# A change to a kernel

A Trainium2 kernel in raw Bass. Each change is traced through the code before it is run; then its result is given, and at the end why.

## The inputs

From the reference program:

~~~python
kernel_name = 'mk_lm_tower_d4_tok_ids768_r4_a88902'
~~~

The reference program's inputs, by name, type and shape:

~~~text
x: int32 [16, 128]
L0_tok_token_emb_table: float32 [119547, 192]
L0_tok_token_type_emb_table: float32 [2, 192]
L0_tok_full_position_emb_table: float32 [128, 192]
L0_attn_Wq: float32 [192, 192]
L0_attn_bq: float32 [192]
L0_attn_Wk: float32 [192, 192]
L0_attn_bk: float32 [192]
L0_attn_Wv: float32 [192, 192]
L0_attn_bv: float32 [192]
L0_ffn_router_w: float32 [16, 192]
L0_ffn_w1: float32 [192, 3072]
L0_ffn_w2: float32 [3072, 192]
L1_attn_norm_w: float32 [192]
L1_attn_norm_b: float32 [192]
L1_attn_in_w: float32 [768, 192]
L1_attn_conv_w: float32 [384, 4]
L1_attn_conv_b: float32 [384]
L1_attn_xproj_w: float32 [44, 384]
L1_attn_dt_w: float32 [384, 12]
L1_attn_dt_b: float32 [384]
L1_attn_A_log: float32 [384, 16]
L1_attn_D: float32 [384]
L1_attn_out_w: float32 [192, 384]
L1_ffn_Wr: float32 [8, 192]
L1_ffn_W1: float32 [8, 768, 192]
L1_ffn_b1: float32 [8, 768]
L1_ffn_W2: float32 [8, 192, 768]
L1_ffn_b2: float32 [8, 192]
L1_ffn_sW1: float32 [768, 192]
L1_ffn_sb1: float32 [768]
L1_ffn_sW2: float32 [192, 768]
L1_ffn_sb2: float32 [192]
L2_attn_w_qkv: float32 [576, 192]
L2_attn_b_qkv: float32 [576]
L2_attn_w_proj: float32 [192, 192]
L2_attn_b_proj: float32 [192]
L2_ffn_P: float32 [8, 192, 16]
L2_ffn_C: float32 [8, 64, 16]
L2_ffn_W1: float32 [8, 64, 16, 32]
L2_ffn_b1: float32 [8, 64, 32]
L2_ffn_W2: float32 [8, 64, 32, 16]
L2_ffn_b2: float32 [8, 64, 16]
L2_ffn_G1: float32 [128, 64]
L2_ffn_g1b: float32 [64]
L2_ffn_G2: float32 [64, 192]
L2_ffn_g2b: float32 [192]
L3_attn_w_qkv: float32 [192, 2304]
L3_attn_scale: float32 [12]
L3_attn_w_out: float32 [768, 192]
L3_attn_b_out: float32 [192]
L3_ffn_switch_w: float32 [192, 8]
L3_ffn_switch_b: float32 [8]
L3_ffn_w1: float32 [8, 192, 768]
L3_ffn_b1: float32 [8, 768]
L3_ffn_w2: float32 [8, 768, 192]
L3_ffn_b2: float32 [8, 192]
~~~

## The kernel

This version passes the check below. Parts that the changes do not touch are left out, as marked.

~~~python
from contextlib import ExitStack
import concourse.bass as bass
from concourse import mybir
F32 = mybir.dt.float32
BF16 = mybir.dt.bfloat16
I32 = mybir.dt.int32
U32 = mybir.dt.uint32
I16 = mybir.dt.int16
BF16_ONE = 0x3F80
ALU = mybir.AluOpType
ACT = mybir.ActivationFunctionType
AX = mybir.AxisListType
P = 128
NB = 16
D = 192
DC = 96
NG = 4
GS = NB // NG
GT = GS * P
T = NB * P
LN_EPS = 1e-5
# ... lines 22 to 24 left out
class Chain:
    def __init__(self, eng, sem):
        self.eng, self.sem, self.base, self.n = eng, sem, 0, 0
    def round(self, i, per_round, before=0):
        assert self.n == before
        self.base, self.n = before + i * per_round, 0
        self.per_round = per_round
    def end_round(self, before=0):
        assert self.n == self.per_round, self.n
        self.n = before
    def after(self, rounds):
        self.base, self.n = rounds * self.per_round, 0
    def step(self, ins):
        self.n += 1
        ins.then_inc(self.sem, 1)
        self.eng.wait_ge(self.sem, self.base + self.n)
# ... lines 41 to 51 left out
    def sb(self, name, shape, dt=F32):
        return self.ctx.enter_context(self.nc.sbuf_tensor(f"{self.name}_{name}", shape, dt))
    def psum(self, name, shape, dt=F32):
        return self.ctx.enter_context(self.nc.psum_tensor(f"{self.name}_{name}", shape, dt))
    def sem(self, name):
        self.sems.append(self.nc.alloc_semaphore(f"{self.name}_{name}"))
        return self.sems[-1]
    def block(self):
        return self.ctx.enter_context(self.nc.Block())
def along(ap, axis, shape):
    return ap.unsqueeze(axis).to_broadcast(shape)
# ... lines 63 to 70 left out
        earlier = s.sb("earlier", [P, P])
# ... lines 72 to 74 left out
        block = s.block()
        @block.sync
        def _(sp):
            sp.dma_start(ids[:], a["ids"]).then_inc(ids_in, 16)
            sp.dma_start(pos[:], a["pos"]).then_inc(consts_in, 16)
            sp.dma_start(types[:], a["types"]).then_inc(consts_in, 16)
            sp.dma_start(earlier[:], a["earlier"]).then_inc(consts_in, 16)
            sp.dma_start(m.ident[:], a["ident"]).then_inc(consts_in, 16)
            sp.dma_start(m.ones[:], a["ones"]).then_inc(consts_in, 16)
            sp.wait_ge(consts_in, 80)
        @block.gpsimd
        def _(pool):
            pool.wait_ge(ids_in, 16)
            for b in range(NB):
                nc.gpsimd.indirect_dma_start(
                    m.h[:, b, :], None, a["table"],
                    bass.IndirectOffsetOnAxis(ap=ids[:, b:b + 1], axis=0)).then_inc(rows_in, 16)
        @block.tensor
        def _(pe):
            pe.wait_ge(sep_ready, 1)
            pe.wait_ge(consts_in, 80)
            nc.tensor.matmul(counts[:, 0:NB], earlier[:], sep[:], start=True, stop=True).then_inc(seg_ready, 1)
# ... lines 97 to 114 left out
def newton_steps(nc, c, rstd, var, work):
    c.step(nc.vector.tensor_tensor(work, rstd, rstd, ALU.mult))
    c.step(nc.vector.tensor_tensor(work, work, var, ALU.mult))
    c.step(nc.vector.tensor_scalar(work, work, -0.5, 0.5, ALU.mult, ALU.add))
    c.step(nc.vector.tensor_tensor(work, work, rstd, ALU.mult))
    c.step(nc.vector.tensor_tensor(rstd, rstd, work, ALU.add))
# ... lines 121 to 131 left out
def norm_stage(nc, m, a, name, src=None, router=None, n_routes=0, affine=None, want_xn=False, add_src=False):
    src = m.h if src is None else src
    with Stage(nc, name) as s:
        sq = s.sb("sq", [P, NB, D])
        tot, runs = s.sb("tot", [P, NB]), s.sb("runs", [P, NB, D // 16])
        mean = s.sb("mean", [P, NB])
        var = s.sb("var", [P, NB])
        std = s.sb("std", [P, NB])
# ... lines 140 to 149 left out
        w_in, dve, var_ready, std_ready = s.sem("w_in"), s.sem("dve"), s.sem("var_ready"), s.sem("std_ready")
# ... lines 151 to 158 left out
        block = s.block()
        @block.sync
        def _(sp):
            if router is not None:
                sp.dma_start(wr[:], a[router]).then_inc(w_in, 16)
            if affine is not None:
                sp.dma_start(gain[:], a[affine[0]]).then_inc(w_in, 16)
                sp.dma_start(shift[:], a[affine[1]]).then_inc(w_in, 16)
# ... lines 167 to 205 left out
        def _(pe):
            if router is not None:
                pe.wait_ge(w_in, 16)
            with pe.Fori(0, NG // 2) as i:
# ... lines 210 to 217 left out
                if router is not None:
                    for k in range(2):
                        pe.wait_ge(cols_ready[k], i + 1)
                        pe.wait_ge(logits_kept[k], i)
                        for t in range(GS):
                            for c in range(2):
                                at = t * n_routes
# ... lines 225 to 229 left out
        def _(act):
            act.wait_ge(var_ready, 1)
            nc.scalar.activation(std[:], var[:], ACT.Sqrt).then_inc(std_ready, 1)
# ... lines 233 to 248 left out
        def _(pool):
            with pool.Fori(0, NG // 2) as i:
                for k in range(2):
                    g = 2 * i + k
                    if want_xn:
                        pool.wait_ge(rows_ready[k], i + 1)
                        nc.gpsimd.tensor_copy(m.xn[:, bass.ds(g * GS, GS), :], rows[k][:]).then_inc(rows_kept[k], 1)
                    pool.wait_ge(cols_ready[k], i + 1)
                    nc.gpsimd.tensor_copy(m.xt[:, :, bass.ds(g * GT, GT)], cols[k][:]).then_inc(cols_kept[k], 1)
# ... lines 258 to 265 left out
def gate_stage(nc, m, a, name, E, top, tie, soft_first, bias=None, keep_probs=False, keep_rank=False):
    with Stage(nc, name) as s:
# ... lines 268 to 272 left out
        whole, part, bits = s.sb("whole", [P, NB, E]), s.sb("part", [P, NB, E]), s.sb("bits", [P, NB, E], I32)
        work = s.sb("work", [P, 2, NB, E, E])
        tie_sb = s.sb("tie", [P, E, E])
        bias_sb = s.sb("bias", [P, E])
        tie_in, dve = s.sem("tie_in"), s.sem("dve")
        block = s.block()
        n_in = 2 if bias else 1
        @block.sync
        def _(sp):
            sp.dma_start(tie_sb[:], a[tie]).then_inc(tie_in, 16)
            if bias:
                sp.dma_start(bias_sb[:], a[bias]).then_inc(tie_in, 16)
        @block.vector
        def _(v):
            c = Chain(v, dve)
            v.wait_ge(tie_in, 16 * n_in)
            wk = [work[:, j] for j in range(2)]
# ... lines 290 to 313 left out
def experts_stage(nc, m, a, name, tiles, func, w1, w2):
    E, NT = len(tiles), sum(tiles)
    NUP = 3
    assert NT % NUP == 0
    with Stage(nc, name) as s:
# ... lines 319 to 324 left out
        w_in, xg_ready = s.sem("w_in"), s.sem("xg_ready")
# ... lines 326 to 328 left out
        block = s.block()
        @block.sync
        def _(sp):
            sp.dma_start(w1_sb[:], a[w1]).then_inc(w_in, 16)
            sp.dma_start(w2_sb[:], a[w2]).then_inc(w_in, 16)
            place, fresh = (x.rearrange("(p r) d -> p (r d)", p=P) for x in (m.slot_scratch, a["slot_fresh"]))
            sp.dma_start(place, fresh).then_inc(cleared, 16)
            sp.wait_ge(cleared, 16)
        @block.gpsimd
        def _(pool):
            with pool.Fori(0, NG) as g:
                pool.wait_ge(up_ready, g * NT)
                nc.gpsimd.tensor_copy(xg[:], m.xt[:, :, bass.ds(g * GT, GT)]).then_inc(xg_ready, 1)
# ... lines 342 to 368 left out
        def _(act):
            act.wait_ge(w_in, 32)
            act.sem_inc(h_ready, NUP)
            with act.Fori(0, NG) as g:
                for e in range(E):
                    act.wait_ge(dn_ready, g * E + max(e - 1, 0))
                    for f in range(tiles[e]):
                        k = sum(tiles[:e]) + f
                        act.wait_ge(up_ready, g * NT + k + 1)
                        nc.scalar.activation(ht[e % 2][:, f, :], up[k % NUP][:], func).then_inc(h_ready, 1)
        @block.vector
        def _(v):
            with v.Fori(0, NG) as g:
                for e in range(E):
                    v.wait_ge(dn_ready, g * E + e + 1)
                    v.wait_ge(dn_added, g * E + e)
                    for t in range(GS):
                        at = m.h[:, bass.ds(g * GS + t, 1), :].rearrange("p a d -> p (a d)")
                        gate = m.gate[:, bass.ds(g * GS + t, 1), e:e + 1].rearrange("p a d -> p (a d)")
                        last = nc.vector.scalar_tensor_tensor(at, dn[e % 2][:, t, 0:D], gate, at, ALU.mult, ALU.add)
                    last.then_inc(dn_added, 1)
E3, F3 = 8, 6
NT3 = 2 * NB + E3
KX = DC + 1
W1_COLS, W2_COLS = 2 * F3 * P, (F3 + 1) * D
XRING, ORING = 6, 4
EARLY = 2
XW = D + 1
def grouped_stage(nc, m, a):
    with Stage(nc, "gr") as s:
# ... lines 399 to 418 left out
        n_tiles, ends, starts = (s.sb(n, [P, E3]) for n in ("n_tiles", "ends", "starts"))
# ... lines 420 to 428 left out
        xs = [s.sb(f"xs{i}", [KX, 2, P]) for i in range(2)]
# ... lines 430 to 438 left out
        (const_in, small_in, w1_in, w2_in, placed, tiles_known, counted, split, cleared, scattered, turned, kept_x,
         homed, w1_ready, w2_ready, up_ready, h_ready, dn_ready, o_ready, s_up, s_h, s_dn, s_added, dve) = (s.sem(n) for n in (
# ... lines 441 to 443 left out
        stored = [s.sem(f"stored{i}") for i in range(ORING)]
        back = [s.sem(f"back{b}") for b in range(NB)]
        block = s.block()
# ... lines 447 to 449 left out
        def _(sp):
            for dst, src in ((later[:].bitcast(I16), "later"), (marks[:], "tile_marks"), (tiles[:], "tile_ids"),
                             (runs[:], "tile_runs"), (homes[:], "tile_homes")):
                sp.dma_start(dst, a[src]).then_inc(const_in, 16)
            for dst, src in ((sw1[:], "L1_sw1"), (sw2[:], "L1_sw2"), (sb1[:], "L1_sb1"), (sb2[:], "L1_sb2")):
                sp.dma_start(dst, a[src]).then_inc(small_in, 16)
# ... lines 456 to 459 left out
            for i in range(NT3):
                if i >= XRING:
                    sp.wait_ge(turned, i - XRING + 1)
                    sp.wait_ge(stored[(i - XRING) % ORING], 16 * ((i - XRING) // ORING + 1))
                sp.dma_start(rows[i % XRING][:], x_rows[i]).then_inc(rows_in[i % XRING], 16)
            sp.wait_ge(w2_ready, NT3)
            for i in range(ORING):
                sp.wait_ge(stored[i], 16 * len(range(i, NT3, ORING)))
            for b in range(NB):
                sp.dma_start(brought[:, b], o_rows[b]).then_inc(back[b], 16)
        @block.gpsimd
        def _(pool):
            def send(i):
                pool.wait_ge(o_ready, i + 1)
                to = rows[i % XRING][:, D:D + 1].bitcast(I32)
                nc.gpsimd.indirect_dma_start(m.home_scratch, bass.IndirectOffsetOnAxis(ap=to, axis=0),
                                             o[i % ORING][:], None).then_inc(stored[i % ORING], 16)
# ... lines 477 to 491 left out
            for i in range(NT3):
# ... lines 493 to 497 left out
                nc.gpsimd.tensor_copy(w1c[i % 2].rearrange("k c f p -> k (c f p)"),
                                      w1[:, bass.ds(e, 1), :].rearrange("k a c -> k (a c)")).then_inc(w1_ready, 1)
                pool.wait_ge(w1_ready, i + 1)
                if i >= 2:
                    pool.wait_ge(dn_ready, i - 1)
                    pool.wait_ge(o_ready, i - 1)
                    send(i - 2)
                nc.gpsimd.tensor_copy(w2c[i % 2][:].rearrange("p f d -> p (f d)"),
                                      w2[:, bass.ds(e, 1), :].rearrange("p a c -> p (a c)")).then_inc(w2_ready, 1)
# ... lines 507 to 509 left out
        def _(pe):
# ... lines 511 to 537 left out
            def up_products(i):
# ... lines 539 to 542 left out
                for f in range(F3):
                    bank = up[i % 2 * 2 + f // 4][:, f % 4 * P:(f % 4 + 1) * P]
                    for c in range(2):
                        last = nc.tensor.matmul(bank, w1c[i % 2][:, c, f, :], xs[i % 2][:, c, :], start=(c == 0),
# ... lines 547 to 549 left out
            def down_products(i):
                pe.wait_ge(h_ready, 2 * (i + 1))
                pe.wait_ge(w2_ready, i + 1)
                if i >= 2:
                    pe.wait_ge(o_ready, i - 1)
# ... lines 555 to 558 left out
            pe.wait_ge(split, 1)
# ... lines 560 to 579 left out
            pe.wait_ge(o_ready, NT3)
# ... lines 581 to 586 left out
        def _(act):
            def keep_shared(g):
                if g >= 2:
                    act.wait_ge(s_dn, GS * (g - 1))
                for f in range(F3):
                    j = g * F3 + f
                    act.wait_ge(s_up, j + 1)
                    nc.scalar.activation(sht[g % 2][:, f, :], up[j % 4][:], ACT.Relu, bias=sb1[:, f:f + 1])\
# ... lines 595 to 608 left out
        def _(v):
# ... lines 610 to 621 left out
            c.step(nc.vector.tensor_tensor(ahead[:], upto[:], picked[:], ALU.subtract))
            c.step(nc.vector.tensor_copy(total[:], upto[:, :, NB - 1]))
            v.sem_inc(split, 1)
            v.wait_ge(counted, 1)
            c.step(nc.vector.tensor_tensor(upto[:], along(marks[:], 1, by_expert),
                                           along(cnt[:, 256:256 + E3], 2, by_expert), ALU.is_lt))
            c.step(nc.vector.tensor_reduce(n_tiles[:], upto[:], AX.X, ALU.add))
            c.step(nc.vector.tensor_tensor_scan(ends[:], m.ones[:, 0:E3], n_tiles[:], 0.0, ALU.mult, ALU.add))
            c.step(nc.vector.tensor_tensor(starts[:], ends[:], n_tiles[:], ALU.subtract))
            c.step(nc.vector.scalar_tensor_tensor(slot[:], along(starts[:], 2, by_expert), float(P),
                                                  cnt[:, 0:E3 * NB].rearrange("p (e t) -> p e t", e=E3),
                                                  ALU.mult, ALU.add))
            for k in range(2):
                c.step(nc.vector.scalar_tensor_tensor(mine[:], chosen, float(k), slot[:].rearrange("p e t -> p t e"),
                                                      ALU.is_equal, ALU.mult))
                c.step(nc.vector.tensor_reduce(place[k][:], mine[:], AX.X, ALU.add))
# ... lines 638 to 640 left out
            c.step(nc.vector.tensor_tensor(past[:], along(tiles[:], 2, ids), along(ends[0:1, :], 1, ids), ALU.is_ge))
            c.step(nc.vector.tensor_reduce(expert[:], past[:], AX.X, ALU.add))
            c.step(nc.vector.tensor_scalar(expert_i[:], expert[:], float(E3 - 1), None, ALU.min))
            v.sem_inc(tiles_known, 1)
            for k in range(2):
                c.step(nc.vector.scalar_tensor_tensor(mine[:], chosen, float(k), gate, ALU.is_equal, ALU.mult))
                c.step(nc.vector.tensor_reduce(share[k][:], mine[:], AX.X, ALU.add))
# ... lines 648 to 655 left out
            def keep_x(i):
                v.wait_ge(turned, i + 1)
                if i >= 2:
                    v.wait_ge(up_ready, 2 * (i - 1))
                nc.vector.tensor_copy(xs[i % 2][0:DC], tr[:, 0:2 * P].rearrange("k (c t) -> k c t", c=2))\
                    .then_inc(kept_x, 1)
            def keep_o(i):
                v.wait_ge(dn_ready, i + 1)
                if i >= ORING:
                    v.wait_ge(stored[i % ORING], 16 * (i // ORING))
                nc.vector.tensor_tensor(o[i % ORING][:], dn[i % 2][:, 0:D], w2c[i % 2][:, F3, :], ALU.add)\
                    .then_inc(o_ready, 1)
            v.wait_ge(cleared, 2)
            for g in range(EARLY):
                add_shared(g)
            keep_x(0)
            for i in range(NT3):
                if i + 1 < NT3:
                    keep_x(i + 1)
                if i:
                    keep_o(i - 1)
            keep_o(NT3 - 1)
            for b in range(NB):
                v.wait_ge(back[b], 16)
                for k in range(2):
                    c.step(nc.vector.scalar_tensor_tensor(m.h[:, b, :], brought[:, b, k], share[k][:, b:b + 1],
                                                          m.h[:, b, :], ALU.mult, ALU.add))
            for g in range(EARLY, NG):
# ... lines 684 to 690 stand in the diff
        wkv = s.sb("wkv", [DC, 2, 2 * D])
        bq = s.sb("bq", [P, HG])
        bk = s.sb("bk", [P, HG])
# ... lines 694 to 753 stand in the diff
                        at = slice(32 * j, 32 * j + HD0)
# ... lines 755 to 804 stand in the diff
                        ret[:, j, :].rearrange("p (g t) -> p g t", g=HG),
# ... lines 806 to 838 stand in the diff
E7, F7 = 8, 6
N_ABOVE = 3
def switch_stage(nc, m, a):
    with Stage(nc, "sw") as s:
        w1 = s.sb("w1", [DC, 2, E7 * F7, P])
        w2 = s.sb("w2", [P, E7 * F7, D])
        b1 = s.sb("b1", [P, E7 * F7])
        b2 = s.sb("b2", [P, E7, D])
        base = s.sb("base", [P, E7])
        trash = s.sb("trash", [P, NB])
        later = s.sb("later", [P, P])
        p_col = s.sb("p_col", [NB, P])
        p_row = s.sb("p_row", [P, T])
        route = s.sb("route", [P, NB, E7], BF16)
        wide = s.sb("wide", [P, NB * D])
        above = [wide[:].bitcast(BF16)[:, i * T:(i + 1) * T] for i in range(N_ABOVE)]
        count = s.sb("count", [P, NB, E7])
        rank = s.sb("rank", [P, NB])
        keep = s.sb("keep", [P, NB])
        start = s.sb("start", [P, NB])
        weight = s.sb("weight", [P, NB])
        fall = s.sb("fall", [P, NB])
        slot_in, slot_out = s.sb("slot_in", [P, NB], I32), s.sb("slot_out", [P, NB], I32)
        zero = s.sb("zero", [SLOT_P, NB * E7])
        rows = [s.sb(f"rows{e}", [SLOT_P, SLOT_T, D]) for e in range(E7)]
        xs = [s.sb(f"xs{i}", [DC, 2, SLOTS]) for i in range(2)]
        ht = [s.sb(f"ht{i}", [P, F7, SLOTS]) for i in range(2)]
# ... lines 866 to 873 left out
        (turned, copied, key_out, key_in, consts_in, zeroed, w_in, compared, counted, placed, scattered,
         turned_x, kept_x, up_ready, h_ready, dn_ready, o_ready, dve) = (s.sem(n) for n in (
             "turned copied key_out key_in consts_in zeroed w_in compared counted placed scattered "
             "turned_x kept_x up_ready h_ready dn_ready o_ready dve").split())
        rows_in = [s.sem(f"rows_in{e}") for e in range(E7)]
        stored = [s.sem(f"stored{i}") for i in range(2)]
        y_in = [s.sem(f"y_in{b}") for b in range(NB)]
        block = s.block()
        @block.sync
        def _(sp):
# ... lines 884 to 898 left out
            for e in range(E7):
                sp.wait_ge(o_ready, e + 1)
                sp.dma_start(o_rows[e], o[e % 2][:].rearrange("p t d -> p (t d)")).then_inc(stored[e % 2], 16)
        @block.gpsimd
        def _(pool):
            nc.gpsimd.memset(zero[:], 0.0).then_inc(zeroed, 1)
            pool.wait_ge(placed, 1)
            for b in range(NB):
                nc.gpsimd.indirect_dma_start(m.switch_scratch,
                                             bass.IndirectOffsetOnAxis(ap=slot_in[:, b:b + 1], axis=0),
                                             m.xn[:, b, :], None).then_inc(scattered, 16)
            pool.wait_ge(placed, 2)
            for i in range(2):
                pool.wait_ge(stored[i], 16 * E7 // 2)
            for b in range(NB):
                nc.gpsimd.indirect_dma_start(y[:, b, :], None, m.out_scratch,
                                             bass.IndirectOffsetOnAxis(ap=slot_out[:, b:b + 1], axis=0))\
                    .then_inc(y_in[b], 16)
        @block.tensor
        def _(pe):
# ... lines 919 to 937 left out
            def up_products(e):
                pe.wait_ge(kept_x, e + 1)
                for f in range(F7):
# ... lines 941 to 943 left out
                    for c in range(2):
                        last = nc.tensor.matmul(up[k % 2][:, 0:SLOTS], w1[:, c, k, :], xs[e % 2][:, c, :],
                                                start=(c == 0), stop=(c == 1))
                    last.then_inc(up_ready, 1)
            def down_products(e):
                pe.wait_ge(h_ready, F7 * (e + 1))
                if e >= 2:
                    pe.wait_ge(o_ready, e - 1)
# ... lines 952 to 968 left out
        def _(act):
            act.wait_ge(turned, 1)
            nc.scalar.activation(p_col[:], col_ps[0:NB, 0:P], ACT.Copy).then_inc(copied, 1)
            act.wait_ge(w_in, 64)
            for e in range(E7):
                if e >= 2:
                    act.wait_ge(dn_ready, e - 1)
                for f in range(F7):
                    k = e * F7 + f
                    act.wait_ge(up_ready, k + 1)
                    nc.scalar.activation(ht[e % 2][:, f, :], up[k % 2][:, 0:SLOTS], ACT.Gelu, bias=b1[:, k:k + 1])\
                        .then_inc(h_ready, 1)
        @block.vector
        def _(v):
# ... lines 983 to 986 left out
            c.step(nc.vector.tensor_tensor(count[:], m.chosen[:], along(base[:], 1, full), ALU.mult))
            c.step(nc.vector.tensor_reduce(start[:], count[:], AX.X, ALU.add))
            v.wait_ge(key_in, 16)
            for j in range(NB):
                if j >= N_ABOVE:
                    v.wait_ge(counted, j - N_ABOVE + 1)
                out, mine, at = above[j % N_ABOVE], m.prob_max[:, j:j + 1], j * P
# ... lines 994 to 997 left out
                nc.vector.scalar_tensor_tensor(out[:, at:at + P], p_row[:, at:at + P], mine, later[:],
                                               ALU.subtract, ALU.is_lt).then_inc(compared, 1)
# ... lines 1000 to 1015 left out
            def keep_x(e):
# ... lines 1017 to 1019 left out
                nc.vector.tensor_copy(xs[e % 2][:], tr[:, :, 0:SLOTS]).then_inc(kept_x, 1)
            def keep_o(e):
                v.wait_ge(dn_ready, e + 1)
                if e >= 2:
                    v.wait_ge(stored[e % 2], 16 * (e // 2))
                nc.vector.tensor_tensor(o[e % 2][:], dn[e % 2][0:SLOT_P, 0:SLOT_T, 0:D],
                                        along(b2[0:SLOT_P, e, :], 1, [SLOT_P, SLOT_T, D]), ALU.add).then_inc(o_ready, 1)
# ... lines 1027 to 1041 left out
HT = SM // ET
# ... lines 1043 to 1051 left out
HOLD = 3
class Own:
    def __init__(self, eng, sem):
        self.eng, self.sem, self.n = eng, sem, 0
# ... lines 1056 to 1061 left out
    def step(self, ins):
        self.need(self.mark(ins))
# ... lines 1064 to 1067 left out
W_CUT = 512
# ... lines 1069 to 1079 left out
def codes_stage(nc, m, a):
    with Stage(nc, "cod") as s:
# ... lines 1082 to 1123 left out
        block = s.block()
# ... lines 1125 to 1131 left out
        def _(sp):
            for dst, src in ((proj[:], "S_proj"), (codes[:], "S_codes")):
                sp.dma_start(dst, a[src]).then_inc(p_in, 16)
            sp.dma_start(w1, a["S_w1"]).then_inc(w1_in, 16)
            for dst, src in ((sel_w[:].bitcast(I16), "sel_w"), (sel_z[:].bitcast(I16), "sel_z"),
                             (sel_g[:].bitcast(I16), "sel_g"), (b2, "S_b2"), (b1[:], "S_b1"), (w2[:], "S_w2"),
                             (g1[:], "S_g1"), (g1b[:], "S_g1b"), (g2[:], "S_g2")):
                sp.dma_start(dst, a[src]).then_inc(w_in, 16)
        @block.gpsimd
        def _(pool):
            nc.gpsimd.memset(wp[:], 0.0).then_inc(zeroed, 1)
            pool.wait_ge(zeroed, 1)
            nc.gpsimd.memset(last_h[SG:SG + 1, :], 1.0).then_inc(zeroed, 1)
        @block.tensor
        def _(pe):
# ... lines 1147 to 1179 left out
            def spread_w1(i, bank):
                sub, at = i // 4, (i % 4) * W_CUT
# ... lines 1182 to 1192 left out
            def second_last(g, i):
                misc_turn(tail_turn(g) + 1 + i)
                for t in range(2):
                    at = (2 * i + t) * P
# ... lines 1197 to 1277 left out
        def _(act):
            def keep(n, dst, src, func=ACT.Copy, bias=0.0):
                act.wait_ge(misc_ready, n + 1)
                nc.scalar.activation(dst, src, func, bias=bias).then_inc(misc_kept, 1)
            def keep_first(n, dst, src):
                act.wait_ge(first_ready, n + 1)
                nc.scalar.activation(dst, src(first_bank[n % len(first_bank)]), ACT.Copy).then_inc(first_kept, 1)
# ... lines 1285 to 1312 left out
            def unit(g, k, j):
# ... lines 1314 to 1318 left out
                nc.scalar.activation(hp[step % HOLD][:, j, :], up[u % BANKS][:], ACT.Gelu_apprx_tanh,
                                     bias=b1[:, sub * HT + f:sub * HT + f + 1]).then_inc(h_ready, 1)
# ... lines 1321 to 1328 left out
            for i in range(N_W):
# ... lines 1330 to 1335 left out
                sub, at = i // 4, (i % 4) * W_CUT
# ... lines 1337 to 1382 left out
        def _(v):
# ... lines 1384 to 1421 left out
            def normed(t):
# ... lines 1423 to 1432 left out
            def unit(g, k, j):
# ... lines 1434 to 1436 left out
                at = hp[step % HOLD][:, j, :]
                nc.vector.tensor_tensor(at, at, gate[u % BANKS][:], ALU.mult).then_inc(gated, 1)
            def add_out(g, i):
                n = tail_turn(g) + 1 + i
                v.wait_ge(misc_ready, n + 1)
                at = m.h[:, g * GS + 2 * i:g * GS + 2 * i + 2, :].rearrange("p t d -> p (t d)")
# ... lines 1443 to 1512 left out
DI, DS, DT, TAPS = 2 * D, 16, 12, 4
MC = DI // P
MS = 4
# ... lines 1516 to 1518 left out
PAD = TAPS - 1
# ... lines 1520 to 1532 left out
def mamba_stage(nc, m, a):
    NIT = ROUNDS_M * DS
    with Stage(nc, "mam") as s:
# ... lines 1536 to 1541 left out
        decay = s.sb("decay", [P, MC, DS])
# ... lines 1543 to 1571 left out
        block = s.block()
# ... lines 1573 to 1661 left out
        def _(pe):
# ... lines 1663 to 1667 left out
            def conv(r, c, bank, ready):
                wait_pre(pe, r // 2)
                for tap in range(TAPS):
                    at = tap if r % 2 == 0 else 2 * PAD - tap
# ... lines 1672 to 1685 left out
            def outputs(g, i):
                pe.wait_ge(finished, 2 * g + 2)
                for t in range(2):
                    at = (2 * i + t) * P
                    for j in range(2 * MC):
                        last = nc.tensor.matmul(misc[:, t * D:(t + 1) * D], ys[:, j // MC, j % MC, at:at + P],
                                                out_w[:, j % MC, :], start=(j == 0), stop=(j == 2 * MC - 1))
                last.then_inc(misc_ready, 1)
# ... lines 1694 to 1704 left out
            def sums(it):
                pe.wait_ge(weighted, it + 1)
                for c in range(MC):
                    last = nc.tensor.matmul(ysum[:, c, :], m.ident[:], st[it % N_ST][:, c, :], start=False,
                                            stop=(it % DS == DS - 1))
                last.then_inc(summed, 1)
# ... lines 1711 to 1841 left out
        def _(v):
# ... lines 1843 to 1863 left out
            def add_out(g, i, n):
                v.wait_ge(misc_ready, n + 1)
                at = m.h[:, g * MS + 2 * i:g * MS + 2 * i + 2, :].rearrange("p t d -> p (t d)")
# ... lines 1867 to 1901 left out
def attention_stage(nc, m, a):
    BH = 3
    with Stage(nc, "att") as s:
        wq = s.sb("wq", [DC, 2, H3 * HD3])
        wk = s.sb("wk", [DC, 2, H3 * HD3])
# ... lines 1907 to 1919 left out
        part = [s.sb(f"part{i}", [P, H3]) for i in range(2)]
# ... lines 1921 to 1935 left out
        block = s.block()
        heads = [P, H3, P]
        @block.sync
        def _(sp):
            for dst, src in ((wq, "A_wq"), (wk, "A_wk"), (wv, "A_wv"), (wo, "A_wo"), (bo, "A_bo"),
                             (scale, "A_scale"), (diag, "A_diag")):
                sp.dma_start(dst[:], a[src]).then_inc(w_in, 16)
# ... lines 1943 to 1960 left out
        def _(pe):
            def scores(b):
                at = slice(b * P, (b + 1) * P)
# ... lines 1964 to 1992 left out
            def outputs(b):
# ... lines 1994 to 2022 left out
        def _(act):
# ... lines 2024 to 2050 left out
            def back(b):
# ... lines 2052 to 2144 left out
        w_in, x_maxed, x_shared, w_ready, wt_ready, dg_ready, row_ready, dve, wt_kept, row_kept = (
            s.sem(n) for n in ("w_in x_maxed x_shared w_ready wt_ready dg_ready row_ready dve wt_kept row_kept").split())
        block = s.block()
        @block.sync
        def _(sp):
            sp.dma_start(w[:], a["Q_w"]).then_inc(w_in, 16)
            sp.dma_start(b_row[:], a["Q_b"]).then_inc(w_in, 16)
        @block.gpsimd
        def _(pool):
            pool.wait_ge(x_maxed, 1)
            nc.gpsimd.partition_all_reduce(x_all[:], x_max[:], P, bass.bass_isa.ReduceOp.max).then_inc(x_shared, 1)
# ... lines 2156 to 2169 left out
        def _(act):
            act.wait_ge(wt_ready, 1)
            for c in range(2):
                last = nc.scalar.activation(z.wt[:, c, :], wt_ps[c][0:DC, :], ACT.Copy)
            last.then_inc(wt_kept, 1)
            act.wait_ge(row_ready, 1)
            nc.scalar.activation(z.w_row[:].rearrange("p (n t) -> p n t", n=2), row_ps[:, :, 0:4 * DC], ACT.Copy)\
                .then_inc(row_kept, 1)
# ... lines 2178 to 2199 left out
def quant_qkv_stage(nc, m, a, z):
    N = NQ8 // 2
    with Stage(nc, "qq") as s:
        x_tile = [s.sb(f"x_tile{i}", [P, D], BF16) for i in range(2)]
        xt = [s.sb(f"xt{i}", [DC, 2, P], BF16) for i in range(2)]
# ... lines 2205 to 2207 left out
        inv = s.sb("inv", [P, 1])
# ... lines 2209 to 2216 left out
        block = s.block()
        @block.gpsimd
        def _(pool):
            with pool.Fori(0, NB // 2) as i:
                for k in range(2):
                    pool.wait_ge(turned[k], i)
                    nc.gpsimd.tensor_copy(x_tile[k][:], z.x_int[:, bass.ds(2 * i + k, 1), :]
                                          .rearrange("p a d -> p (a d)")).then_inc(taken[k], 1)
            pool.wait_ge(maxed, 1)
            nc.gpsimd.partition_all_reduce(all_max2[:], all_max[:], P, bass.bass_isa.ReduceOp.max).then_inc(shared, 1)
# ... lines 2227 to 2245 left out
        def _(act):
            with act.Fori(0, NB // 2) as i:
                for k in range(2):
                    act.wait_ge(turned[k], i + 1)
                    act.wait_ge(acc_ready[k], i)
                    nc.scalar.activation(xt[k][:].rearrange("p c t -> p (c t)"), t_ps[k][0:DC, 0:2 * P], ACT.Copy)\
                        .then_inc(copied[k], 1)
# ... lines 2253 to 2286 left out
def quant_heads_stage(nc, m, a, z):
    NH, W = H0, HG * P
    with Stage(nc, "qh") as s:
        scaled = s.sb("scaled", [P, NQ8])
# ... lines 2291 to 2312 left out
        block = s.block()
        heads = [P, NH, P]
# ... lines 2315 to 2319 left out
        def _(pool):
            nc.gpsimd.memset(qk8[:], 0.0).then_inc(cleared, 1)
        @block.tensor
        def _(pe):
            def scores(b):
                pe.wait_ge(taken, b + 1)
                pe.wait_ge(qkt_copied, b)
                for n in range(2):
                    for g in range(HG):
                        at = (n * HG + g) * P
# ... lines 2330 to 2362 left out
        def _(act):
# ... lines 2364 to 2368 left out
            def lower(b):
# ... lines 2370 to 2372 left out
                for n in range(NH):
                    j, g = n // HG, n % HG
                    last = nc.scalar.activation(x[b % 2][:, n, :], sc[:, j, g * P:(g + 1) * P], ACT.Identity,
                                                bias=down[b % 2][:, n:n + 1])
# ... lines 2377 to 2415 left out
        def _(v):
# ... lines 2417 to 2432 left out
            def maxima(b):
                v.wait_ge(sc_ready, b + 1)
                scores = sc[:, :, 0:W].rearrange("p j (g t) -> p j g t", t=P)
# ... lines 2436 to 2485 left out
def quant_out_stage(nc, m, a, z):
    with Stage(nc, "qo") as s:
# ... lines 2488 to 2495 left out
        part = [s.sb(f"part{i}", [P, D]) for i in range(2)]
        t_ps = [s.psum(f"t_ps{i}", [P, 1024], BF16) for i in range(2)]
        acc = [s.psum(f"acc{i}", [P, 512]) for i in range(2)]
        w_in, maxed, shared, c8_ready, dve = (s.sem(n) for n in "w_in maxed shared c8_ready dve".split())
# ... lines 2500 to 2504 left out
        block = s.block()
        @block.sync
        def _(sp):
            sp.dma_start(b_row[:], a["Q_bp"]).then_inc(w_in, 16)
        @block.gpsimd
        def _(pool):
            pool.wait_ge(maxed, 1)
            nc.gpsimd.partition_all_reduce(c_all[:], c_max[:], P, bass.bass_isa.ReduceOp.max).then_inc(shared, 1)
            pool.wait_ge(c8_ready, 1)
            with pool.Fori(0, NB // 2) as i:
                for k in range(2):
                    pool.wait_ge(turned[k], i)
                    nc.gpsimd.tensor_copy(c_tile[k][:], c8[:, bass.ds(2 * i + k, 1), :]
                                          .rearrange("p a d -> p (a d)")).then_inc(taken[k], 1)
# ... lines 2519 to 2536 left out
        def _(act):
            with act.Fori(0, NB // 2) as i:
                for k in range(2):
                    act.wait_ge(turned[k], i + 1)
                    act.wait_ge(acc_ready[k], i)
                    nc.scalar.activation(ct[k][:].rearrange("p c t -> p (c t)"), t_ps[k][0:DC, 0:2 * P], ACT.Copy)\
                        .then_inc(copied[k], 1)
        @block.vector
        def _(v):
# ... lines 2546 to 2559 left out
            done = c.n
            with v.Fori(0, NB // 2) as i:
                for k in range(2):
                    at = done + 4 * i + 2 * k
# ... lines 2564 to 2611 left out
        for at in C_ROWS:
# ... lines 2613 to 2707 left out
    for at in C_ROWS:
# ... lines 2709 to 2747 left out
        m.xt = s.sb("xt", [DC, 2, T])
# ... lines 2749 to 2755 left out
        m.scratch = nc.dram_tensor("heads_scratch", [NB, H0, P, HD0], F32).ap()
# ... lines 2757 to 2766 left out
            stored = st.sem("stored")
            block = st.block()
            @block.sync
            def _(sp):
                sp.dma_start(out.rearrange("b s d -> s b d"), m.h[:]).then_inc(stored, 16)
                sp.wait_ge(stored, 16)
# ... lines 2773 to 2784 left out
~~~

## The check

Each version is built for the chip and then run in the instruction-level simulator with its race detector on. The run must end, and the outputs must be finite and agree with the reference within bounds. A version can fail by a data race, a semaphore race, a deadlock, NaN or inf, wrong values, a read of memory that it has not written, or a refusal by the build. The simulator fills memory that was never written with NaN and refuses most reads of bytes that still belong to an earlier tile.

## Change 1, to the kernel above

~~~diff
--- before.py
+++ after.py
@@ -684,7 +684,9 @@
                 add_shared(g)
 H0, HD0 = 12, 16
 HG, HJ = 3, 4
+RET_GROUPS = (4, 4, 4, 2, 2)
 def retention_stage(nc, m, a, scratch):
+    ends = [sum(RET_GROUPS[:i + 1]) - 1 for i in range(len(RET_GROUPS))]
     with Stage(nc, "ret") as s:
         wq = s.sb("wq", [DC, 2, HG * P])
         wk = s.sb("wk", [DC, 2, HG * P])
@@ -694,60 +696,61 @@
         bkv = s.sb("bkv", [P, 2 * D])
         decay = s.sb("decay", [P, P])
         mean_w = s.sb("mean_w", [P, P])
-        xs = s.sb("xs", [DC, 2, P])
         q = s.sb("q", [P, HG, P])
         k = s.sb("k", [P, HG, P])
         kv = [s.sb(f"kv{i}", [P, 2 * D]) for i in range(2)]
         ret = s.sb("ret", [P, HJ, HG * P])
-        o = s.sb("o", [P, H0, HD0])
-        sq = s.sb("sq", [P, H0, HD0])
-        rs = s.sb("rs", [P, H0])
-        rsq = s.sb("rsq", [P, H0])
-        var, std = s.sb("var", [P, H0]), s.sb("std", [P, H0])
+        o = s.sb("o", [P, NB, H0, HD0])
+        sq = s.sb("sq", [P, 4, H0, HD0])
+        rs, rsq, var, std, inv, mid = (s.sb(n, [P, 4, H0]) for n in ("rs", "rsq", "var", "std", "inv", "mid"))
         back = s.sb("back", [P, NB, D])
         q_ps, k_ps, kv_ps = (s.psum(n, [P, 512]) for n in ("q_ps", "k_ps", "kv_ps"))
         sc = s.psum("sc", [P, HJ, 512])
         o_ps = s.psum("o_ps", [P, 512])
-        w_in, xs_ready, proj_ready = s.sem("w_in"), s.sem("xs_ready"), s.sem("proj_ready")
-        qkv_ready, sc_ready, ret_ready = s.sem("qkv_ready"), s.sem("sc_ready"), s.sem("ret_ready")
-        o_ready, rs_ready, mean_ready = s.sem("o_ready"), s.sem("rs_ready"), s.sem("mean_ready")
-        rsq_ready, var_ready, eps_added = s.sem("rsq_ready"), s.sem("var_ready"), s.sem("eps_added")
-        std_ready, normed, stored = s.sem("std_ready"), s.sem("normed"), s.sem("stored")
-        back_in, dve = s.sem("back_in"), s.sem("dve")
+        names = ("wq_in wk_in w_in q_made q_kept k_made k_kept kv_made kv_kept sc_ready ret_ready o_ready o_added "
+                 "rs_ready mean_ready mean_kept rsq_ready var_ready eps_added std_ready normed stored back_in dve").split()
+        (wq_in, wk_in, w_in, q_made, q_kept, k_made, k_kept, kv_made, kv_kept, sc_ready, ret_ready, o_ready, o_added,
+         rs_ready, mean_ready, mean_kept, rsq_ready, var_ready, eps_added, std_ready, normed, stored, back_in, dve) = (
+             s.sem(n) for n in names)
         block = s.block()
+        def batches(i):
+            return slice(ends[i] + 1 - RET_GROUPS[i], ends[i] + 1)
         @block.sync
         def _(sp):
-            for dst, src in ((wq, "L0_wq"), (wk, "L0_wk"), (wkv, "L0_wkv"), (bq, "L0_bq"), (bk, "L0_bk"),
-                             (bkv, "L0_bkv"), (decay, "decay"), (mean_w, "mean_w")):
-                sp.dma_start(dst[:], a[src]).then_inc(w_in, 16)
-            with sp.Fori(0, NB) as b:
-                sp.wait_ge(normed, b + 1)
-                sp.dma_start(scratch[bass.ds(b, 1)].rearrange("b h s d -> s (b h) d"), o[:]).then_inc(stored, 16)
-            sp.wait_ge(stored, 16 * NB)
-            sp.dma_start(back[:], scratch.rearrange("b h s d -> b (h s d)")
-                         .rearrange("b (s e) -> s b e", e=D)).then_inc(back_in, 16)
-        @block.gpsimd
-        def _(pool):
-            with pool.Fori(0, NB) as b:
-                pool.wait_ge(proj_ready, b)
-                nc.gpsimd.tensor_copy(xs[:], m.xt[:, :, bass.ds(b * P, P)]).then_inc(xs_ready, 1)
+            for dst, src, done in ((wq, "L0_wq", wq_in), (bq, "L0_bq", wq_in), (wk, "L0_wk", wk_in),
+                                   (bk, "L0_bk", wk_in), (wkv, "L0_wkv", w_in), (bkv, "L0_bkv", w_in),
+                                   (decay, "decay", w_in), (mean_w, "mean_w", w_in)):
+                sp.dma_start(dst[:], a[src]).then_inc(done, 16)
+            for i in range(len(ends)):
+                sp.wait_ge(normed, i + 1)
+                for b in range(NB)[batches(i)]:
+                    sp.dma_start(scratch[b:b + 1].rearrange("b h s d -> s (b h) d"), o[:, b]).then_inc(stored, 16)
+                sp.wait_ge(stored, 16 * (ends[i] + 1))
+                sp.dma_start(back[:, batches(i), :], scratch[batches(i)].rearrange("b h s d -> b (h s d)")
+                             .rearrange("b (s e) -> s b e", e=D)).then_inc(back_in, 16)
         @block.tensor
         def _(pe):
-            pe.wait_ge(w_in, 16 * 8)
             def projections(b):
-                pe.wait_ge(xs_ready, b + 1)
-                pe.wait_ge(qkv_ready, b)
-                for w, ps in ((wq, q_ps), (wk, k_ps)):
+                at = slice(b * P, (b + 1) * P)
+                for w, ps, kept, made in ((wq, q_ps, q_kept, q_made), (wk, k_ps, k_kept, k_made)):
+                    pe.wait_ge(kept, b)
                     for g in range(HG):
                         for c in range(2):
-                            nc.tensor.matmul(ps[:, g * P:(g + 1) * P], w[:, c, g * P:(g + 1) * P], xs[:, c, :],
-                                             start=(c == 0), stop=(c == 1))
+                            last = nc.tensor.matmul(ps[:, g * P:(g + 1) * P], w[:, c, g * P:(g + 1) * P],
+                                                    m.xt[:, c, at], start=(c == 0), stop=(c == 1))
+                    last.then_inc(made, 1)
+                    if b == 0 and w is wq:
+                        pe.wait_ge(wk_in, 32)
+                if b == 0:
+                    pe.wait_ge(w_in, 64)
+                pe.wait_ge(kv_kept, b)
                 for c in range(2):
-                    last = nc.tensor.matmul(kv_ps[:, 0:2 * D], xs[:, c, :], wkv[:, c, :],
+                    last = nc.tensor.matmul(kv_ps[:, 0:2 * D], m.xt[:, c, at], wkv[:, c, :],
                                             start=(c == 0), stop=(c == 1))
-                last.then_inc(proj_ready, 1)
+                last.then_inc(kv_made, 1)
             def scores(b):
-                pe.wait_ge(qkv_ready, b + 1)
+                pe.wait_ge(q_kept, b + 1)
+                pe.wait_ge(k_kept, b + 1)
                 pe.wait_ge(ret_ready, b)
                 for g in range(HG):
                     for j in range(HJ):
@@ -755,50 +758,73 @@
                         last = nc.tensor.matmul(sc[:, j, g * P:(g + 1) * P], k[at, g, :], q[at, g, :],
                                                 start=True, stop=True)
                 last.then_inc(sc_ready, 1)
-            def outputs(b, par):
+            def outputs(b):
                 pe.wait_ge(ret_ready, b + 1)
-                pe.wait_ge(normed, b)
+                pe.wait_ge(kv_kept, b + 1)
+                pe.wait_ge(o_added, b)
+                pe.wait_ge(mean_kept, sum(e <= b - 1 for e in ends))
+                pe.wait_ge(eps_added, sum(e <= b - 2 for e in ends))
                 for g in range(HG):
                     for j in range(HJ):
                         hd = slice((g * HJ + j) * HD0, (g * HJ + j + 1) * HD0)
                         last = nc.tensor.matmul(o_ps[:, hd], ret[:, j, g * P:(g + 1) * P],
-                                                kv[par][:, D + hd.start:D + hd.stop], start=True, stop=True)
+                                                kv[b % 2][:, D + hd.start:D + hd.stop], start=True, stop=True)
                 last.then_inc(o_ready, 1)
-                pe.wait_ge(rs_ready, b + 1)
-                nc.tensor.matmul(o_ps[:, 256:256 + H0], mean_w[:], rs[:], start=True, stop=True)\
-                    .then_inc(mean_ready, 1)
-                pe.wait_ge(rsq_ready, b + 1)
-                nc.tensor.matmul(o_ps[:, 288:288 + H0], mean_w[:], rsq[:], start=True, stop=True)\
-                    .then_inc(var_ready, 1)
+            def means(i):
+                n = RET_GROUPS[i] * H0
+                pe.wait_ge(rs_ready, i + 1)
+                nc.tensor.matmul(o_ps[:, 256:256 + n], mean_w[:], rs[:].rearrange("p b h -> p (b h)")[:, 0:n],
+                                 start=True, stop=True).then_inc(mean_ready, 1)
+            def variances(i):
+                n = RET_GROUPS[i] * H0
+                pe.wait_ge(rsq_ready, i + 1)
+                pe.wait_ge(o_added, min(ends[i] + 2, NB))
+                nc.tensor.matmul(o_ps[:, 320:320 + n], mean_w[:], rsq[:].rearrange("p b h -> p (b h)")[:, 0:n],
+                                 start=True, stop=True).then_inc(var_ready, 1)
+            pe.wait_ge(wq_in, 32)
             projections(0)
-            with pe.Fori(0, NB // 2 - 1) as i:
-                for par in range(2):
-                    b = 2 * i + par
-                    scores(b)
+            for b in range(NB):
+                scores(b)
+                if b - 1 in ends:
+                    means(ends.index(b - 1))
+                if b - 2 in ends:
+                    variances(ends.index(b - 2))
+                if b + 1 < NB:
                     projections(b + 1)
-                    outputs(b, par)
-            scores(NB - 2)
-            projections(NB - 1)
-            outputs(NB - 2, 0)
-            scores(NB - 1)
-            outputs(NB - 1, 1)
+                outputs(b)
+            means(len(ends) - 1)
+            variances(len(ends) - 1)
         @block.scalar
         def _(act):
-            with act.Fori(0, NB) as b:
-                act.wait_ge(eps_added, b + 1)
-                nc.scalar.activation(std[:], var[:], ACT.Sqrt).then_inc(std_ready, 1)
+            def keep_qk(b):
+                for dst, ps, bias, made, kept in ((q, q_ps, bq, q_made, q_kept), (k, k_ps, bk, k_made, k_kept)):
+                    act.wait_ge(made, b + 1)
+                    act.wait_ge(sc_ready, b)
+                    for g in range(HG):
+                        last = nc.scalar.activation(dst[:, g, :], ps[:, g * P:(g + 1) * P], ACT.Identity,
+                                                    bias=bias[:, g:g + 1])
+                    last.then_inc(kept, 1)
+            def roots(i):
+                act.wait_ge(eps_added, i + 1)
+                n = RET_GROUPS[i]
+                nc.scalar.activation(std[:, 0:n], var[:, 0:n], ACT.Sqrt).then_inc(std_ready, 1)
+            act.wait_ge(wq_in, 32)
+            act.wait_ge(wk_in, 32)
+            keep_qk(0)
+            for b in range(NB):
+                if b - 2 in ends:
+                    roots(ends.index(b - 2))
+                if b + 1 < NB:
+                    keep_qk(b + 1)
+            roots(len(ends) - 1)
         @block.vector
         def _(v):
             c = Chain(v, dve)
-            v.wait_ge(w_in, 16 * 8)
-            def biased(b, par):
-                v.wait_ge(proj_ready, b + 1)
-                for dst, ps, bias in ((q, q_ps, bq), (k, k_ps, bk)):
-                    nc.vector.tensor_tensor(dst[:], ps[:, 0:HG * P].rearrange("p (g t) -> p g t", g=HG),
-                                            along(bias[:], 2, [P, HG, P]), ALU.add)
-                nc.vector.tensor_tensor(kv[par][:], kv_ps[:, 0:2 * D], bkv[:], ALU.add).then_inc(qkv_ready, 1)
-            def sequence(b, par, more=True):
-                c.round(b, 9)
+            def biased(b):
+                v.wait_ge(kv_made, b + 1)
+                v.wait_ge(o_added, max(b - 1, 0))
+                nc.vector.tensor_tensor(kv[b % 2][:], kv_ps[:, 0:2 * D], bkv[:], ALU.add).then_inc(kv_kept, 1)
+            def decayed(b):
                 v.wait_ge(sc_ready, b + 1)
                 for j in range(HJ):
                     last = nc.vector.tensor_tensor(
@@ -806,33 +832,61 @@
                         sc[:, j, 0:HG * P].rearrange("p (g t) -> p g t", g=HG),
                         along(decay[:], 1, [P, HG, P]), ALU.mult)
                 last.then_inc(ret_ready, 1)
-                if more:
-                    biased(b + 1, 1 - par)
+            def gather(b):
                 v.wait_ge(o_ready, b + 1)
-                v.wait_ge(stored, 16 * b)
-                heads = [P, H0, HD0]
-                c.step(nc.vector.tensor_tensor(o[:], o_ps[:, 0:D].rearrange("p (h d) -> p h d", d=HD0),
-                                               kv[par][:, 0:D].rearrange("p (h d) -> p h d", d=HD0), ALU.add))
-                nc.vector.tensor_reduce(rs[:], o[:], AX.X, ALU.add).then_inc(rs_ready, 1)
-                v.wait_ge(mean_ready, b + 1)
-                c.step(nc.vector.tensor_tensor(o[:], o[:], along(o_ps[:, 256:256 + H0], 2, heads), ALU.subtract))
-                c.step(nc.vector.tensor_tensor(sq[:], o[:], o[:], ALU.mult))
-                nc.vector.tensor_reduce(rsq[:], sq[:], AX.X, ALU.add).then_inc(rsq_ready, 1)
-                v.wait_ge(var_ready, b + 1)
-                nc.vector.tensor_scalar(var[:], o_ps[:, 288:288 + H0], LN_EPS, None, ALU.add).then_inc(eps_added, 1)
-                v.wait_ge(std_ready, b + 1)
-                c.step(nc.vector.reciprocal(rs[:], std[:]))
-                newton_steps(nc, c, rs[:], var[:], std[:])
-                nc.vector.tensor_tensor(o[:], o[:], along(rs[:], 2, heads), ALU.mult).then_inc(normed, 1)
-                c.end_round()
-            biased(0, 0)
-            with v.Fori(0, NB // 2 - 1) as i:
-                for par in range(2):
-                    sequence(2 * i + par, par)
-            sequence(NB - 2, 0)
-            sequence(NB - 1, 1, more=False)
-            v.wait_ge(back_in, 16)
-            nc.vector.tensor_tensor(m.h[:], m.h[:], back[:], ALU.add)
+                nc.vector.tensor_tensor(o[:, b], o_ps[:, 0:D].rearrange("p (h d) -> p h d", d=HD0),
+                                        kv[b % 2][:, 0:D].rearrange("p (h d) -> p h d", d=HD0), ALU.add)\
+                    .then_inc(o_added, 1)
+            def sums(i):
+                n = RET_GROUPS[i]
+                v.wait_ge(o_added, ends[i] + 1)
+                nc.vector.tensor_reduce(rs[:, 0:n], o[:, batches(i)], AX.X, ALU.add).then_inc(rs_ready, 1)
+            def centre(i):
+                n = RET_GROUPS[i]
+                heads = [P, n, H0, HD0]
+                x, part = o[:, batches(i)], sq[:, 0:n]
+                mean = o_ps[:, 256:256 + n * H0].rearrange("p (b h) -> p b h", h=H0)
+                v.wait_ge(mean_ready, i + 1)
+                nc.vector.tensor_copy(mid[:, 0:n], mean).then_inc(mean_kept, 1)
+                v.wait_ge(mean_kept, i + 1)
+                c.step(nc.vector.tensor_tensor(x, x, along(mid[:, 0:n], 3, heads), ALU.subtract))
+                c.step(nc.vector.tensor_tensor(part, x, x, ALU.mult))
+                nc.vector.tensor_reduce(rsq[:, 0:n], part, AX.X, ALU.add).then_inc(rsq_ready, 1)
+            def scaled(i):
+                n = RET_GROUPS[i]
+                heads = [P, n, H0, HD0]
+                x = o[:, batches(i)]
+                spread = o_ps[:, 320:320 + n * H0].rearrange("p (b h) -> p b h", h=H0)
+                v.wait_ge(var_ready, i + 1)
+                nc.vector.tensor_scalar(var[:, 0:n], spread, LN_EPS, None, ALU.add).then_inc(eps_added, 1)
+                v.wait_ge(std_ready, i + 1)
+                c.step(nc.vector.reciprocal(inv[:, 0:n], std[:, 0:n]))
+                newton_steps(nc, c, inv[:, 0:n], var[:, 0:n], std[:, 0:n])
+                nc.vector.tensor_tensor(x, x, along(inv[:, 0:n], 3, heads), ALU.mult).then_inc(normed, 1)
+            def add_back(i):
+                v.wait_ge(back_in, 16 * (i + 1))
+                nc.vector.tensor_tensor(m.h[:, batches(i), :], m.h[:, batches(i), :], back[:, batches(i), :], ALU.add)
+            v.wait_ge(w_in, 64)
+            biased(0)
+            for b in range(NB):
+                decayed(b)
+                if b - 1 in ends:
+                    centre(ends.index(b - 1))
+                if b - 2 in ends:
+                    scaled(ends.index(b - 2))
+                if b - 4 in ends:
+                    add_back(ends.index(b - 4))
+                if b + 1 < NB:
+                    biased(b + 1)
+                gather(b)
+                if b in ends:
+                    sums(ends.index(b))
+            last = len(ends) - 1
+            centre(last)
+            scaled(last)
+            for i in range(len(ends)):
+                if ends[i] + 4 >= NB:
+                    add_back(i)
 CAP = int(1.25 * T / 8)
 SLOT_P, SLOT_T = 108, 3
 SLOTS = SLOT_P * SLOT_T
~~~

### Trace

1. Hunks in order.
 - Header: `RET_GROUPS = (4, 4, 4, 2, 2)`, so `ends` = [3, 7, 11, 13, 15].
 - Buffers: `xs` goes. `o` becomes [P, 16, 12, 16] and `sq` [P, 4, 12, 16]. `rs, rsq, var, std, inv, mid` become [P, 4, 12].
 - Semaphores: weights are split over `wq_in`, `wk_in`, `w_in`; projections over q, k and kv made/kept pairs; `o_added` and `mean_kept` are new.
 - Sync: stores and read-back go by group, on `stored` and `back_in`.
 - Pool block: removed; PE reads `m.xt` directly.
 - PE: static loop; means at columns 256.. and variances at 320.. of `o_ps`.
 - ACT: takes the q and k bias adds besides the roots.
 - Vector: `biased`, `decayed`, `gather`, `sums`, `centre`, `scaled`, `add_back`.

2. Weights. `wq` and `bq` give `wq_in` 32, `wk` and `bk` give `wk_in` 32, and four loads give `w_in` 64. PE waits 32, then 32 after the first q products, then 64. ACT waits both 32s and Vector waits 64. Every wait asks for its semaphore's whole total, so no partial mix can meet it. `mean_w` is under the 64, before `means`.

3. Operands. `m.xt[:, c, at]` is [96, 128] fp32, moving for q and k and stationary for kv, against 96-partition weights. It replaces a Pool copy of the same bytes. ACT's `bias=bias[:, g:g + 1]` is [128, 1], matching the old broadcast of `bq` over t. In `centre`, `heads` is [P, n, 12, 16]: three free dims, with `mid` broadcast over the last. The mean ends at column 304 and the variance at 368, below 512. Banks are 3 + 4 + 1 = 8. `o` adds about 11.25 KiB per partition; the full total cannot be formed from the printed lines.

4. q and k handoff. Does `keep_qk(b)` overwrite q under `scores(b-1)`? It waits `sc_ready, b`, which closes that. `scores(b)` waits `q_kept` and `k_kept` at b+1, and `projections(b)` rewrites `q_ps` only after `q_kept` b. The increment on the last of three activations covers the others, since the Trainium skill's PSUM page gives ScalarE and VectorE queues as strict FIFO.

5. kv handoff. `biased(b+1)` writes `kv[(b+1)%2]`, last read by `outputs(b-1)` and `gather(b-1)`. Its wait is `o_added` >= b, and `gather(b-1)` had itself waited `o_ready` b. `kv_ps` is rewritten only after `kv_kept` b.

6. Bank `o_ps`, where PE writes and Vector reads share all partitions.
 - b=4: `means(0)` waits `rs_ready` 1, behind `o_added` 4. `outputs(4)` waits `mean_kept` 1, so the copy to `mid` is over.
 - b=5: `variances(0)` waits `rsq_ready` 1 and `o_added` 5, so `gather(4)` is over. `outputs(5)` waits `eps_added` 1.
 - b=13: `variances(2)`; `outputs(13)` needs `eps_added` 3 and `mean_kept` 3.
 - b=15: `variances(3)`; `outputs(15)` needs `eps_added` 4 and `mean_kept` 4.
 - Tail: `means(4)`, then `variances(4)` with `o_added` min(17, 16) = 16.
 No two engines meet in the bank.

7. Deadlock? At b=5 ACT enters `roots(0)` before `keep_qk(6)`. `eps_added` 1 comes from `scaled(0)`, behind `decayed(5)`, behind `scores(5)`, which needs `q_kept` 6 from `keep_qk(5)` at ACT's b=4. `variances(0)` needs only Vector's b=4 work. At b=13, `roots(2)` likewise needs `scores(13)`, fed by `keep_qk(13)` at ACT's b=12. At b=15, `roots(3)` needs `scaled(3)`, which needs `variances(3)`; PE has `rsq_ready` 4 and `o_added` 15 from Vector's b=14. No cycle.

8. Small buffers. `rs` is rewritten by `sums(i+1)` after `centre(i)` waited `mean_ready`. `rsq` is rewritten by `centre(i+1)` after `scaled(i)` waited `var_ready`. `std` and `var` pass between engines under `eps_added` and `std_ready`; each Newton step is stepped and waited. `gather` is waited through `o_added` before `sums` reads it. These close.

9. Stores. For group i, SP sends `o[:, b]` after `normed` i+1 and waits `stored` >= 16 * (ends[i] + 1), namely 64, 128, 192, 224, 256. Each is the total of everything issued, so the DRAM read-back sees complete data. The group slices through both rearranges keep the old mapping, batch by batch.

10. Read-back: `back_in` takes 16 from each of five DMAs, and SP never waits on it. `add_back(i)` waits `16 * (i + 1)`. Can DMA i+1 be in flight while that wait is pending? The Trainium skill's DMA page warns that a transfer adds its 16 in pieces, that completion is not FIFO per issuing engine, and that two in-flight DMAs on one semaphore let a wait pass early.
 - i=0: `add_back(0)` runs at Vector's b=7. Back 1 needs `normed` 2 from `scaled(1)` at b=9, later on Vector. Ordered.
 - i=1: `add_back(1)` is at b=11; back 2 needs `normed` 3 from b=13. Ordered.
 - i=2: `add_back(2)` is at b=15, yet `scaled(3)` stands above it in the same trip and gives `normed` 4. SP may then send batches 12 and 13, wait `stored` 224, and issue back 3, with nothing waiting for back 2. Vector's wait for 48 may still be pending, and increments of back 2 and back 3 can meet it together.
 - i=3: `scaled(4)` gives `normed` 5 before `add_back(3)` waits 64, so back 4 may add to the same count.

11. Does some other edge order back 2 before back 3? SP's waits after issuing back 2 are on `normed` 4 and `stored` 224. `normed` 4 comes from `scaled(3)`, whose inputs run through PE and ACT and never touch `back_in`; Vector's last `back_in` wait before it is `add_back(1)`, for 32. `stored` counts other transfers. In time, back 2 has two whole batches in which to land, so the values would usually be right, but nothing enforces it. Elsewhere the kernel gives separately awaited transfers their own semaphores: `back[b]` in `grouped_stage` and `y_in[b]` in `switch_stage`.

12. The first three groups were spaced so that `add_back` precedes the next `normed`; the two short groups lose that at 11→13 and 13→15. The same early pass would also be an unordered read of `back`, but the shared count is its cause and is met at the wait. All else closes, so the forecast is a semaphore race on `back_in`, first at the wait for 48. The remaining doubt is whether the detector counts DMAs of one queue as ordered.

Verdict before the run: it fails with a semaphore race (chance of passing: 30 in 100).

### Result

The version passed the check. It also gave the right result on a Trainium2 chip.

## Why change 1 passed

A near version failed with a data race:

~~~text
PsumBankConflict: PSUM bank conflict (core 0): PE WRITE(ret_o_ps) and the earlier DVE READ(ret_o_ps) both use PSUM bank 7, partitions 0-31, and nothing orders them: the earlier instruction is DVE instruction #87 and engine PE is only synchronized with DVE instructions through #86.
Prior Instruction I-1423 : DVE TensorTensor wait:S[ret_mean_ready]>=1 out=[dt.float32@ret_o_set:[[3072, 128], [1, 768]]] in=[dt.float32@ret_o_set:[[3072, 128], [1, 768]], dt.float32@ret_o_ps_set+256:[[512, 128], [1, 48], [0, 16]]] op=AluOpType.subtract  update:S[ret_dve]++1
[cut]
~~~

From that version to this one:

~~~diff
--- before.py
+++ after.py
@@ -703,5 +703,5 @@
         o = s.sb("o", [P, NB, H0, HD0])
         sq = s.sb("sq", [P, 4, H0, HD0])
-        rs, rsq, var, std, inv = (s.sb(n, [P, 4, H0]) for n in ("rs", "rsq", "var", "std", "inv"))
+        rs, rsq, var, std, inv, mid = (s.sb(n, [P, 4, H0]) for n in ("rs", "rsq", "var", "std", "inv", "mid"))
         back = s.sb("back", [P, NB, D])
         q_ps, k_ps, kv_ps = (s.psum(n, [P, 512]) for n in ("q_ps", "k_ps", "kv_ps"))
@@ -709,7 +709,7 @@
         o_ps = s.psum("o_ps", [P, 512])
         names = ("wq_in wk_in w_in q_made q_kept k_made k_kept kv_made kv_kept sc_ready ret_ready o_ready o_added "
-                 "rs_ready mean_ready rsq_ready var_ready eps_added std_ready normed stored back_in dve").split()
+                 "rs_ready mean_ready mean_kept rsq_ready var_ready eps_added std_ready normed stored back_in dve").split()
         (wq_in, wk_in, w_in, q_made, q_kept, k_made, k_kept, kv_made, kv_kept, sc_ready, ret_ready, o_ready, o_added,
-         rs_ready, mean_ready, rsq_ready, var_ready, eps_added, std_ready, normed, stored, back_in, dve) = (
+         rs_ready, mean_ready, mean_kept, rsq_ready, var_ready, eps_added, std_ready, normed, stored, back_in, dve) = (
              s.sem(n) for n in names)
         block = s.block()
@@ -763,4 +763,6 @@
                 pe.wait_ge(kv_kept, b + 1)
                 pe.wait_ge(o_added, b)
+                pe.wait_ge(mean_kept, sum(e <= b - 1 for e in ends))
+                pe.wait_ge(eps_added, sum(e <= b - 2 for e in ends))
                 for g in range(HG):
                     for j in range(HJ):
@@ -777,4 +779,5 @@
                 n = RET_GROUPS[i] * H0
                 pe.wait_ge(rsq_ready, i + 1)
+                pe.wait_ge(o_added, min(ends[i] + 2, NB))
                 nc.tensor.matmul(o_ps[:, 320:320 + n], mean_w[:], rsq[:].rearrange("p b h -> p (b h)")[:, 0:n],
                                  start=True, stop=True).then_inc(var_ready, 1)
@@ -845,5 +848,7 @@
                 mean = o_ps[:, 256:256 + n * H0].rearrange("p (b h) -> p b h", h=H0)
                 v.wait_ge(mean_ready, i + 1)
-                c.step(nc.vector.tensor_tensor(x, x, along(mean, 3, heads), ALU.subtract))
+                nc.vector.tensor_copy(mid[:, 0:n], mean).then_inc(mean_kept, 1)
+                v.wait_ge(mean_kept, i + 1)
+                c.step(nc.vector.tensor_tensor(x, x, along(mid[:, 0:n], 3, heads), ALU.subtract))
                 c.step(nc.vector.tensor_tensor(part, x, x, ALU.mult))
                 nc.vector.tensor_reduce(rsq[:, 0:n], part, AX.X, ALU.add).then_inc(rsq_ready, 1)
~~~

The likeliest break was bank 7, `o_ps`, which PE writes while Vector reads. In the near version `centre` subtracted straight from `o_ps`. The message names that read: DVE #87, waiting `ret_mean_ready` >= 1, at offset 256, 48 columns (four batches of 12 heads), so `centre(0)`. PE was synchronised only through #86. The PE write is cut from the message, but the code leaves only `outputs(4)`: it is the one PE write of the bank between `means(0)`, which that read waits for, and `variances(0)`, which waits `rsq_ready` 1 from after the read. The waits of `outputs(4)` (`ret_ready` 5, `kv_kept` 5, `o_added` 4) are all met by work that precedes that read.

Here the mean goes to `mid` with `.then_inc(mean_kept, 1)`, and `outputs(4)` has `pe.wait_ge(mean_kept, sum(e <= b - 1 for e in ends))`, which is 1. The `eps_added` wait covers the later read of `spread`; `o_added, min(ends[i] + 2, NB)` puts `gather(4)` before `variances(0)`. The rule is in the message and on the Trainium skill's PSUM page: two engines in one bank and quadrant need an order, whatever the columns.

`back_in` also holds. SP issues the fourth read-back only after `stored` 224. The stores span 128 partitions, so each uses 16 engines, and by the Trainium skill's DMA page each engine's increment lands after its earlier writes, those of the third read-back included. Whether the simulator uses this rule is not shown.

The trace in hindsight. The forecast was wrong. Step 11 failed: "`stored` counts other transfers", and so "nothing enforces it". It assumed that completion of a store says nothing about an earlier read-back. Step 10 cited the page's warning about increments that mix, but not its rule that a semaphore increment is strongly ordered after every earlier write from the same engine. So its "nothing waiting for back 2", and its claims that back 2 and back 3, and then back 4, can mix their counts at the waits for 48 and 64, are false too.

The printed code supplies the rest. SP issues the third read-back, then the stores of batches 12 and 13, then `sp.wait_ge(stored, 16 * (ends[i] + 1))`. `o[:, b]`, the scratch side viewed as `s (b h) d`, and both sides of the read-back all have 128 as slowest dimension, hence 16 engines each. At 224 every engine has posted its store increment, so the third read-back's data and increments have landed. The same holds at 256 before the fifth. Step 12's race and its "unordered read of `back`" fall with this; the passing version has neither. Step 6's bank argument was right.

To carry over. Where several HWDGE transfers of one queue share one semaphore, check whether a wait on a transfer issued later on that queue, all of them using 16 engines, stands before the next issue; its strongly ordered increments can close the mixing. When PE work is moved ahead in a shared PSUM bank, pair every Vector read of that bank with a wait before the next PE write.
